# A change to a kernel

A Trainium2 kernel in raw Bass. Each change is traced through the code before it is run; then its result is given, and at the end why.

## The inputs

From the reference program:

~~~python
kernel_name = 'mk_decoder_preln_d4_seqx_r8_71f38a'
~~~

The reference program's inputs, by name, type and shape:

~~~text
x: float32 [32, 64, 128]
ctx_1024: float32 [32, 64, 128]
fside_BxS2_0: float32 [32, 64]
mask_BxS2_ff1: float32 [32, 64]
L0_attn_W: float32 [128, 384]
L0_attn_b: float32 [384]
L0_xattn_ig_kernel: float32 [384, 4]
L0_xattn_ig_bias: float32 [4]
L0_xattn_fg_kernel: float32 [384, 4]
L0_xattn_fg_bias: float32 [4]
L0_xattn_outnorm_weight: float32 [4, 32]
L0_ffn_clip_x: float32 [1]
L0_ffn_clip_down: float32 [1]
L0_ffn_w_gate: float32 [352, 128]
L0_ffn_w_up: float32 [352, 128]
L0_ffn_w_down: float32 [128, 352]
L1_attn_Wq: float32 [128, 128]
L1_attn_bq: float32 [128]
L1_attn_Wk: float32 [128, 128]
L1_attn_bk: float32 [128]
L1_attn_Wv: float32 [128, 128]
L1_attn_bv: float32 [128]
L1_attn_Wo: float32 [128, 128]
L1_attn_bo: float32 [128]
L1_attn_gamma: float32 [16]
L1_xattn_Wq: float32 [128, 128]
L1_xattn_Wk: float32 [128, 32]
L1_xattn_Wv: float32 [128, 32]
L1_xattn_Wo: float32 [128, 128]
L1_xattn_time_bias_weight: float32 []
L1_ffn_ln1_w: float32 [128]
L1_ffn_ln1_b: float32 [128]
L1_ffn_ln2_w: float32 [128]
L1_ffn_ln2_b: float32 [128]
L1_ffn_conv_w: float32 [128, 1, 3]
L1_ffn_attn_w: float32 [128, 384]
L1_ffn_proj_w: float32 [128, 128]
L1_ffn_router_w: float32 [128, 4]
L1_ffn_expert_wv: float32 [4, 128, 1024]
L1_ffn_expert_proj: float32 [4, 512, 128]
L2_attn_W_qkv: float32 [128, 384]
L2_xattn_W: float32 [128, 256]
L2_xattn_b: float32 [128]
L2_ffn_centroids: float32 [8, 128]
L2_ffn_W1: float32 [8, 128, 512]
L2_ffn_b1: float32 [8, 512]
L2_ffn_W2: float32 [8, 512, 128]
L2_ffn_b2: float32 [8, 128]
L3_attn_W_in: float32 [3072, 128]
L3_attn_b_in: float32 [3072]
L3_attn_W_out: float32 [128, 1024]
L3_attn_b_out: float32 [128]
L3_xattn_W_v: float32 [128, 128]
L3_xattn_b_v: float32 [128]
L3_xattn_W_k: float32 [128, 128]
L3_xattn_b_k: float32 [128]
L3_xattn_W_q: float32 [128, 128]
L3_xattn_b_q: float32 [128]
L3_xattn_W_o: float32 [128, 128]
L3_xattn_b_o: float32 [128]
L3_ffn_gate_w: float32 [64, 128]
L3_ffn_gate_b: float32 [64]
L3_ffn_expert_w: float32 [64, 128, 128]
L3_ffn_expert_b: float32 [64, 128]
~~~

## The kernel

This version passes the check below. Parts that the changes do not touch are left out, as marked.

~~~python
from contextlib import ExitStack
from itertools import zip_longest
import numpy as np
import concourse.bass as bass
from concourse import mybir
from concourse.alu_op_type import AluOpType as ALU
ACT = mybir.ActivationFunctionType
F32 = mybir.dt.float32
BF16 = mybir.dt.bfloat16
I32 = mybir.dt.int32
AX = mybir.AxisListType.X
RMAX = bass.bass_isa.ReduceOp.max
NSEQ, SEQ, D = 32, 64, 128
A_GROUPS = 2
HALVES = 2
P = 128
TILES = NSEQ * SEQ // P
# ... lines 18 to 22 left out
BPG = 2 * TPG
TOK = TPG * P
T2, B2, N2 = TPG // HALVES, BPG // HALVES, TOK // HALVES
# ... lines 26 to 36 left out
CONSTS = [("ident", 128), ("bd_causal", 128), ("causal", 64), ("tri01", 64), ("tri_bd", 128),
          ("blockones", 128), ("ones", 128), ("eye64", 64), ("headmask", 4), ("cos8", 8), ("sin8", 8),
          ("cosF", 64), ("sinF", 64), ("cosFq", 64), ("sinFq", 64), ("pos", 1), ("desc", 64),
          ("before", 128), ("row", 1), ("rowgroup", 4), ("rowgroup_q", 4)]
W_A = [("w0_qkv", 384), ("w0_gates", 24), ("fside", 16), ("mask", 16)]
W_D = [("w1q", 128), ("w1k", 128), ("w1v", 128), ("w1o", 128),
       ("x1q", 128), ("x1k", 128), ("x1v", 128), ("x1o", 128),
# ... lines 44 to 47 left out
VECS = [("b0q", 1), ("b0k", 1), ("b1q", 1), ("b1k", 1), ("ln1w", 1), ("ln1b", 1), ("ln2w", 1), ("ln2b", 1),
        ("conv", 3), ("b3q", 8), ("b3qs", 8), ("b3k", 8), ("b3ks", 8), ("b3xq", 1), ("b3xk", 1),
        ("b0v", 128), ("gate0b", 8), ("onw", 128), ("b1v", 64), ("b1o", 128), ("gamma", 16), ("x2bias", 128),
        ("b3v", 512), ("b3o", 128), ("b3xv", 64), ("b3xo", 128), ("gate3b", 64),
        ("clip_x", 1), ("clip_down", 1), ("tbw", 1)]
STEP0 = {"l1x": 0, "l1f": 4, "l3a": 0, "l3x": 4}
STAGE = {"l1a": "d1", "l1x": "d1", "l1f": "d1", "l3a": "d3", "l3x": "d3"}
STREAMS, PAIRS = 4, 2
# ... lines 56 to 62 stand in the diff
GROUPED = {"l1a": 0, "l1x": 1, "l1f": 2, "l3x": 0}
SC64 = 64.0 ** -0.5
N_NORMS = 4
SLOT_TILES1, SLOT_TILES2 = TILES + E1 - 1, 2 * TILES + E2 - 1
EXP1, EXP2 = 2 * DFF1 + 4 * D, DFF2 + 4 * D + 4
RING, AHEAD = 4, 2
PART_TILES = [slice(0, TILES // 2), slice(TILES // 2, TILES)]
EXPERTS, PICKS = {"m1": E1, "m2": E2}, {"m1": 1, "m2": 2}
def offsets(parts):
    at, out = 0, {}
# ... lines 73 to 78 left out
        self.sem, self.per, self.made = sem, per, 0
    def at(self, g, k):
        return g * self.per + (k + 1)
class Part:
    def __init__(self, sig, base, per):
        self.sig, self.sem, self.base, self.per = sig, sig.sem, base, per
# ... lines 85 to 90 left out
    def at(self, g, k):
        return self.base + g * self.per + (k + 1)
# ... lines 93 to 95 left out
    def did(self, ins, sig=None):
        sig = sig or self.sig
        ins.then_inc(sig.sem, 1)
        sig.made += 1
        self.last = (sig.sem, sig.made)
        return ins
    def sync(self):
        self.eng.wait_ge(*self.last)
class Work:
    def __init__(self, T, xg, xn, xnT, ctxT, qT, kT, soft, probsT, v_tm, t_a, bigD, oraw, vbd0, stats, mv, rstd, veps, mlw,
                 small, peak):
        self.T = T
        self.xg, self.xn, self.xnT, self.ctxT, self.qT, self.kT = xg, xn, xnT, ctxT, qT, kT
        self.soft, self.probsT, self.v_tm, self.t_a = soft, probsT, v_tm, t_a
        self.bigD, self.oraw, self.vbd0, self.mlw = bigD, oraw, vbd0, mlw
        self.stats, self.mv, self.rstd, self.veps, self.small, self.peak = stats, mv, rstd, veps, small, peak
# ... lines 112 to 125 left out
def first_tile(g, s):
    return round_of(g, s) * TPG + s % HALVES * T2
# ... lines 128 to 133 left out
class Banks:
    def __init__(self, filled, act_read, dve_read, psum):
        self.filled, self.read, self.psum = filled, {"act": act_read, "dve": dve_read}, psum
        self.next, self.claims = 0, [None] * BANKS
        self.fill_no, self.read_no, self.place, self.reader = {}, {}, {}, {}
# ... lines 139 to 141 left out
    def claim(self, pe, g, key, reader):
        while self.claims[self.next] is not None and self.claims[self.next] not in self.read_no:
            self.next = (self.next + 1) % BANKS
        before = self.claims[self.next]
        if before is not None:
# ... lines 147 to 150 left out
        self.reader[g, key] = reader
# ... lines 152 to 154 left out
    def fill(self, g, key, ins):
        reader, n = self.reader[g, key], self.stream(key)
        self.counts[reader][n] += 1
        self.read_no[g, key] = (reader, self.counts[reader][n])
# ... lines 159 to 161 left out
    def wait_read(self, eng, g, key):
        reader, k = self.read_no[g, key]
        eng.wait_ge(self.read[reader][self.stream(key)].sem, k)
    def take(self, eng, g, key):
        eng.wait_ge(self.filled.sem, self.fill_no[g, key])
        return self.bank(g, key)
    def done(self, own, g, key, ins):
        reader, k = self.read_no[g, key]
        own.did(ins, self.read[reader][self.stream(key)])
        assert self.read[reader][self.stream(key)].made == k, (g, key, k)
def build(nc, io, out, stop=99):
# ... lines 173 to 176 left out
    with ExitStack() as ctx:
# ... lines 178 to 190 left out
        C = {n: consts[:, o:o + k] for n, (o, k) in OC.items()}
# ... lines 192 to 202 left out
        xn = sb("xn", [P, TPG, D])
        xnT = sb("xnT", [P, TOK])
        ctxT = sb("ctxT", [P, TOK])
        region_a = sb("region_a", [P, 8192])
        region_b = sb("region_b", [P, 8192])
# ... lines 208 to 233 left out
        t_b = sb("t_b", [P, 3, TOK])
# ... lines 235 to 255 left out
        rstd = sb("rstd", [P, TPG])
# ... lines 257 to 265 left out
        bg1 = sb("bg1", [P, 4])
# ... lines 267 to 271 left out
        bigD = t_b[:, 0:2, :].rearrange("p a t -> p (a t)").rearrange("p (j n) -> p j n", j=TPG)
        ranks = t_b[:, 0:2, :].rearrange("p a (t e) -> p (a t) e", e=E3)
# ... lines 274 to 300 left out
        W0 = Work(TPG, xg=xg[:, :, :], xn=xn[:, :, :], xnT=xnT[:, :], ctxT=ctxT[:, :], qT=qT[:, :], kT=kT[:, :],
                  soft=soft[:, :, :], probsT=probsT[:, :, :], v_tm=v_tm, t_a=t_a[:, :, :], bigD=bigD, oraw=oraw,
                  vbd0=vbd0, stats=stats[:, :, :], mv=mv[:, :, :], rstd=rstd[:, :], veps=veps[:, :], mlw=mlw, small=small, peak=gm[:, 1:2])
        at = {"a": 2048, "b": BPG * 132, "c": 2048 + TPG * 132}
# ... lines 305 to 312 left out
        W1 = Work(TPG, xg=y_g, xn=in_tiles(room("a", 512)), soft=in_rows(room("a", 2048)), probsT=in_rows(room("a", 2048)),
# ... lines 314 to 317 left out
                  stats=sb("stats1", [P, TPG, 6]), mv=sb("mv1", [P, TPG, 2]), rstd=sb("rstd1", [P, TPG]),
                  veps=sb("veps1", [P, TPG]), mlw=mlw1, small=small_of[1], peak=gm[:, 7:8])
        WORK = [W0, W1]
        set0 = dict(xg=xg[:, :, :], xn=xn[:, :, :], xnT=xnT[:, :], ctxT=ctxT[:, :], qT=qT[:, :], kT=kT[:, :], soft=soft[:, :, :],
                    probsT=probsT[:, :, :], mT=mT[:, :, :], t_a=t_a[:, :, :], t_b=t_b[:, :, :], stats=stats[:, :, :], mv=mv[:, :, :],
                    rstd=rstd[:, :], veps=veps[:, :], y_g=y_g[:, :, :], oT=oT[:, :], vbd=vbd[:, :, :, :, :], hpad=hpad[:, :, :],
                    mx=mx[:, :, :], rs=rs[:, :, :], g4=g4[:, :, :], small=[small_of[i] for i in range(HALVES)])
        at.update({"a": 0, "b": 0, "c": 0})
        set1 = dict(xg=in_tiles(room("b", TOK)), xn=in_tiles(room("b", TOK)), xnT=room("b", TOK), qT=room("b", TOK), kT=room("b", TOK),
                    y_g=in_tiles(room("b", TOK)), oT=room("c", TOK))
        set1["small"] = [room("c", 256).rearrange("p (a k) -> p a k", a=8) for _ in range(HALVES)]
        set1.update(soft=in_rows(room("a", 4 * TOK)), probsT=in_rows(room("a", 4 * TOK)),
                    vbd=room("a", BPG * 144).rearrange("p (b q e d) -> p b q e d", b=BPG, q=8, e=2),
                    hpad=room("a", BPG * (SEQ + 2)).rearrange("p (s t) -> p s t", s=BPG))
        at.update({"b": 3648, "c": 1792})
        set1.update(ctxT=room("b", TOK), t_a=in_rows(room("b", 3 * TOK)), mT=in_rows(room("b", 4 * TOK)),
                    stats=room("b", 6 * TPG).rearrange("p (j k) -> p j k", j=TPG), mv=room("b", 2 * TPG).rearrange("p (j k) -> p j k", j=TPG),
                    rstd=room("b", TPG), veps=room("b", TPG), mx=room("b", 8 * TPG).rearrange("p (j k) -> p j k", j=TPG),
                    rs=room("b", 32 * HALVES).rearrange("p (i k) -> p i k", i=HALVES), g4=in_tiles(room("c", 256)), t_b=in_rows(room("c", 3 * TOK)))
        assert at["a"] <= 6144 and at["b"] <= 8192 and at["c"] <= 4096
        def half(s):
            M, i = (set0, set1)[s // HALVES], s % HALVES
            xg, xn, xnT, ctxT, qT, kT = (M[n] for n in ("xg", "xn", "xnT", "ctxT", "qT", "kT"))
            soft, probsT, mT, t_a, t_b, y_g, oT = (M[n] for n in ("soft", "probsT", "mT", "t_a", "t_b", "y_g", "oT"))
            stats, mv, rstd, veps, vbd, hpad = (M[n] for n in ("stats", "mv", "rstd", "veps", "vbd", "hpad"))
            mx, rs, g4 = (M[n] for n in ("mx", "rs", "g4"))
            T, B, N = slice(T2 * i, T2 * i + T2), slice(B2 * i, B2 * i + B2), slice(N2 * i, N2 * i + N2)
            def tiles(ap):
                return ap.rearrange("p (j e) -> p j e", j=T2)
            W = Work(T2, xg=xg[:, T, :], xn=xn[:, T, :], xnT=xnT[:, N], ctxT=ctxT[:, N], qT=qT[:, N], kT=kT[:, N],
                     soft=soft[:, T, :], probsT=probsT[:, T, :], v_tm=tiles(mT[:, 0, N]), t_a=t_a[:, :, N], bigD=None, oraw=None,
                     vbd0=None, stats=stats[:, T, :], mv=mv[:, T, :], rstd=rstd[:, T], veps=veps[:, T], mlw=None,
# ... lines 350 to 355 stand in the diff
            return W
        HALF = [half(s) for s in range(STREAMS)]
        def context_of(s):
            return ("ctxT_d", "ctxT_x")[s // HALVES]
        g_flat = g4[:, :, :].rearrange("p j e -> p (j e)")
        PT = STREAMS * T2
        W_PICK = Work(PT, xg=None, xn=None, xnT=None, ctxT=None, qT=None, kT=None, soft=None, probsT=None, v_tm=None,
                      t_a=g_flat.rearrange("p (a n) -> p a n", a=2), bigD=None, oraw=None, vbd0=None, stats=None, mv=None, rstd=None,
                      veps=None, mlw=None, small=mlw[:, 5:10, :], peak=None)
        W_PICK.logits, W_PICK.turned = g_flat[:, 0:64], g_flat[:, 64:128]
        W_PICK.gT = t_b[0:E2, 0:2, :]
# ... lines 367 to 372 left out
        def bc(ap, shape):
            return ap.to_broadcast(shape)
# ... lines 375 to 377 left out
        def stage(d, name, s):
            base = sum(ROUNDS[e] * SIGNALS[e][name] for e in SIGNALS if e < d)
            return Part(sig(("d_" + name, s), 0), base, SIGNALS[d][name])
        def norm_sig(ph, name):
            return sig(ph + "_" + name, N_NORMS) if ph[0] == "a" else stage(ph[0:2], name, int(ph[3:]))
# ... lines 383 to 397 left out
        def part_key(name, part, what):
            return 0, ((name, STREAMS), what, part)
        def all_scattered(eng, name, part):
            rows = {"m1": 0, "m2": TILES}[name] + PICKS[name] * PART_TILES[part].stop
            eng.wait_ge(scattered(), 16 * rows)
# ... lines 403 to 414 left out
        def _(pe):
# ... lines 416 to 425 left out
            def turn(B, g, key, src, reader="act", T=TPG):
                b = B.claim(pe, g, key, reader)
                for j in range(T):
                    src_j = src(j)
                    ins = tr(b[:, P * j:P * j + P], src_j)
                B.fill(g, key, ins)
            def norm_turn(B, g, key, xn_sig, n, W):
                def src(j):
# ... lines 434 to 436 left out
                    return W.xn[:, j, :]
                turn(B, g, key, src, T=W.T)
            def full(B, g, key, w, rhs, reader):
                b = B.claim(pe, g, key, reader)
                B.fill(g, key, mm(b[:, 0:rhs.shape[1]], w, rhs))
            def token_rows(B, g, key, lhs, rhs, n, reader="dve"):
                b = B.claim(pe, g, key, reader)
# ... lines 444 to 450 left out
            for i in range(2):
                pe.wait_ge(sig("setup_diag", 2).sem, i + 1)
                full(S_, 0, ("ct_rows", i), C["blockones"], t_a[:, i, :], "dve")
                full(S_, 0, ("mask_rows", i), C["blockones"], t_b[:, i, :], "dve")
# ... lines 455 to 468 left out
            def single_head(B, g, t, wqkv, n_ln, xn_sig, probs, W):
# ... lines 470 to 472 left out
                full(B, g, (t, "q"), wqkv[:, 0:D], W.xnT[:, :], "act")
                full(B, g, (t, "k"), wqkv[:, D:2 * D], W.xnT[:, :], "act")
# ... lines 475 to 482 left out
                turn(B, g, (t, "pT"), lambda j: W.soft[:, 0, P * j:P * j + P], T=W.T)
# ... lines 484 to 545 left out
            def xi_turn(q):
                pe.wait_ge(sig("b_xq", GROUPS).sem, q + 1)
                turn(B_, 0, ("xiT", q), lambda j: xn_all[:, TOK * q + P * j:TOK * q + P * j + P])
            xi_turn(0)
            for q in range(GROUPS):
                B_.wait_read(pe, 0, ("xiT", q))
                for c in range(NCH0):
                    for name, w, reader in (("gate", wgT, "act"), ("up", wuT, "dve")):
                        b = B_.claim(pe, 0, (name, q, c), reader)
# ... lines 555 to 583 left out
            def project_out(g, t, W, w):
                D_.wait_read(pe, g, (t, "o"))
                turn(D_, g, (t, "oT"), lambda j: W.o_tm[:, j, :], T=T2)
                yield
                D_.wait_read(pe, g, (t, "oT"))
# ... lines 589 to 596 stand in the diff
                def scores(i):
                    b = D_.claim(pe, g, (t, "s", i), "dve")
                    wait_grouped(g, (t, "q"), s, i)
                    for tt in range(2):
                        for e in range(2):
                            q = 2 * tt + e
                            ins = mm(b[64 * e:64 * e + 64, 256 * tt:256 * tt + 256], seq(W.grouped4[i], q),
                                     W.mT[:, :, SEQ * q:SEQ * q + SEQ])
                    D_.fill(g, (t, "s", i), ins)
                def probs_turn(i):
                    b = D_.claim(pe, g, (t, "pT", i), "act")
                    EX = stage(STAGE[t[0]], "exp", s)
# ... lines 609 to 624 left out
            def program_d1(g, s, W):
                XN = stage("d1", "xn", s)
                yield
                t = ("l1a", s)
                norm_turn(D_, g, (t, "xnT"), XN, 0, W)
                yield
# ... lines 631 to 637 stand in the diff
                    if n < 4:
                        b = D_.claim(pe, g, (t, "s", n), "dve")
                        wait_grouped(g, (t, "k"), s, n)
                        for q in range(4):
                            for e in range(2):
                                o = SEQ * q
                                ins = mm(b[64 * e:64 * e + 64, P * q:P * q + P], W.grouped4[n][:, o:o + SEQ],
# ... lines 645 to 653 left out
                wait_load(pe, context_of(s), g)
                full(D_, g, (t, "k"), C["x1k"], W.ctxT, "act")
                yield
                norm_turn(D_, g, (t, "xnT"), XN, 1, W)
# ... lines 658 to 664 stand in the diff
                yield
                yield
                t = ("l1f", s)
                norm_turn(D_, g, (t, "xnT"), XN, 2, W)
                yield
                READY = stage("d1", "ready", s)
                pe.wait_ge(READY.sem, READY.at(g, 0))
                b = D_.claim(pe, g, (t, "qk"), "dve")
                for j in range(T2):
                    ins = mm(b[:, 256 * j:256 * j + 256], tile(W.xnT, j), C["f1qk"])
                D_.fill(g, (t, "qk"), ins)
# ... lines 676 to 683 stand in the diff
                yield
                t = ("l1m", s)
                norm_turn(D_, g, (t, "xnT"), XN, 3, W)
                yield
            def program_d2(g, s, W):
                XN = stage("d2", "xn", s)
                yield
                yield from single_head(D_, g, ("l2a", s), C["w2_qkv"], 0, XN, stage("d2", "exp", s), W)
# ... lines 692 to 696 left out
                READY = stage("d2", "ready", s)
                pe.wait_ge(READY.sem, READY.at(g, 0))
                b = D_.claim(pe, g, (t, "out"), "dve")
                for j in range(T2):
# ... lines 701 to 707 left out
            def pick_experts(name, g):
                t, E = ("l1m" if name == "m1" else "l2m"), EXPERTS[name]
                b = D_.claim(pe, g, ((t, STREAMS), "logits"), "dve")
                for s in range(STREAMS):
                    D_.wait_read(pe, g, ((t, s), "xnT"))
                    for j in range(T2):
                        k = T2 * s + j
# ... lines 715 to 717 left out
            def expert_bias(g):
# ... lines 719 to 728 left out
                for i in range(2):
                    b = D_.claim(pe, g, (t, "bias", i), "dve")
# ... lines 731 to 733 left out
                    D_.fill(g, (t, "bias", i), ins)
                yield
            def program_d3(g, s, W):
                XN = stage("d3", "xn", s)
# ... lines 738 to 741 left out
                def heads8(hh):
                    t = ("l3a", s, hh)
                    for k, names in enumerate((("w3q", "w3qs"), ("w3k", "w3ks"))):
                        for c in range(4):
                            for i in range(2):
                                o = P * (4 * hh + c)
                                full(D_, g, (t, "p", k, c, i), C[names[i]][:, o:o + P], W.xnT, "dve")
                        yield
                    for i in range(T2):
# ... lines 751 to 758 left out
                    QK = stage("d3", "ready", s)
# ... lines 760 to 773 left out
                    for j in range(T2):
                        b = D_.claim(pe, g, (t, "pT", j), "act")
                        EX = stage("d3", "exp", s)
# ... lines 777 to 781 left out
                    for j in range(T2):
                        b = D_.claim(pe, g, (t, "o", j), "dve")
                        D_.wait_read(pe, g, (t, "pT", j))
                        D_.wait_read(pe, g, (t, "v", T2 - 1))
# ... lines 786 to 792 left out
                    for j in range(T2):
# ... lines 794 to 800 left out
                    D_.wait_read(pe, g, (t, "oT", T2 - 1))
                    for j in range(T2):
# ... lines 803 to 809 left out
                full(D_, g, (t, "k"), C["x3k"], W.ctxT, "act")
# ... lines 811 to 815 left out
                full(D_, g, (t, "q"), C["x3q"], W.xnT, "act")
# ... lines 817 to 819 left out
            def route(name, part):
                E, own = EXPERTS[name], PART_TILES[part]
                hot = counted[name][:, own, :]
                n = own.stop - own.start
                b = R_.claim(pe, *part_key(name, part, "count"), "dve")
                made = sig(name + "_hot", 0)
                pe.wait_ge(made.sem, part + 1)
# ... lines 827 to 835 left out
                pe.wait_ge(sig(name + "_table", 1).sem, part + 1)
# ... lines 837 to 919 left out
            R_.wait_read(pe, 0, ("bias", GROUPS - 1))
# ... lines 921 to 946 left out
        def _(act):
            def run(own, o, i, f=ACT.Copy, sig_=None, **k):
                own.did(nc.scalar.activation(o, i, f, **k), sig_)
            def evac(B, own, g, key, o, width=512, view=None, rows=slice(0, P), f=ACT.Identity, **k):
                b = B.take(act, g, key)[rows, 0:width]
                B.done(own, g, key, nc.scalar.activation(o, view(b) if view else b, f, **k))
            def masked(B, own, g, key, bias, W):
                b = B.take(act, g, key)
                for r in range(4):
                    ins = nc.scalar.activation(W.mT[:, r, :], b[:, 0:N2], ACT.Identity, scale=C["headmask"][:, r:r + 1],
                                               **({"bias": bias[:, r:r + 1]} if bias is not None else {}))
# ... lines 958 to 960 left out
            def exp_and_log(own, x, y, z, sig_):
                run(own, y, x, ACT.Exp)
                own.sync()
                run(own, z, y, ACT.Ln, sig_, bias=C_tiny)
            def grouped(own, g, key, scale, bias, s, W):
                b = D_.take(act, g, key)
                for i in range(4):
                    ins = nc.scalar.activation(W.grouped4[i], b[:, 0:N2], ACT.Identity, scale=scale[:, i:i + 1],
                                               **({"bias": bias[:, i:i + 1]} if bias is not None else {}))
                    if i < 3:
                        own.did(ins, stage(STAGE[key[0][0]], "rowgroup", s))
                D_.done(own, g, key, ins)
            def single_head(B, own, g, t, shift, exp, bq=None, bk=None, W=None, newton=False):
                evac(B, own, g, (t, "xnT"), W.xnT, P * W.T)
                yield
                evac(B, own, g, (t, "q"), W.qT, P * W.T, **({"bias": bq} if bq is not None else {}))
                evac(B, own, g, (t, "k"), W.kT, P * W.T, **({"bias": bk} if bk is not None else {}))
                yield
                act.wait_ge(shift.sem, shift.at(g, 0))
                if newton:
                    exp_and_log(own, W.soft[:, 0, :], W.soft[:, 1, :], W.soft[:, 2, :], exp)
                else:
                    run(own, W.soft[:, 0, 0:P * W.T], W.soft[:, 0, 0:P * W.T], ACT.Exp, exp)
# ... lines 984 to 989 left out
            run(own, gm[:, 4:5], C["clip_x"], ACT.Exp, scale=-1.0)
            run(own, gm[:, 5:6], C["clip_down"], ACT.Exp, sig("setup_clip", 1), scale=-1.0)
            T = sig("setup_tdiff", 2)
            for i in range(2):
                act.wait_ge(T.sem, T.at(0, i))
                run(own, tbias[:, 8 * i:8 * i + 8, :], tbias[:, 8 * i:8 * i + 8, :], ACT.Ln,
                    sig("setup_tlog", 2), bias=1.0)
            def program_a(own, g, s, W):
# ... lines 998 to 1007 left out
                run(own, W.mlw[:, 1, :], W.mlw[:, 0, :], ACT.Exp, scale=-1.0)
                own.sync()
                run(own, W.mlw[:, 2, :], W.mlw[:, 1, :], ACT.Ln, sig(("a_softplus", s), 1), bias=1.0)
# ... lines 1011 to 1023 left out
                run(own, W.mlw[:, 9, :], W.mlw[:, 8, :], ACT.Exp, sig(("a_expmax", s), 1), scale=-1.0)
                own.sync()
                for j in range(TPG):
                    run(own, W.bigD[:, j, :], W.soft[:, j, 256:512], ACT.Ln, sig(("a_dlog", s), 4), bias=C_tiny)
# ... lines 1028 to 1038 left out
            for q in range(GROUPS):
                if q > 0:
                    B_.take(act, 0, ("up", q - 1, NCH0 - 1))
                evac(B_, own, 0, ("xiT", q), xiT[:, :], bias=C_negmagic)
                if q == 0:
                    act.wait_ge(sig("b_scales", 1).sem, 1)
                for c in range(NCH0):
                    if q > 0:
                        B_.wait_read(act, 0, ("up", q - 1, c))
                    evac(B_, own, 0, ("gate", q, c), soft[0:FF0C, c, :], rows=slice(0, FF0C), f=ACT.Silu,
                         scale=wsc[0:FF0C, 8 + c:9 + c])
            own = Own(act, sig("act_done", 0))
            for q in range(GROUPS):
# ... lines 1052 to 1054 left out
                run(own, hi[:, :, :], h_all[:, :, TOK * q:TOK * q + TOK], ACT.Identity, sig("c_hi", GROUPS),
                    bias=C_negmagic[0:FF0C, :])
            def softmax_heads(own, g, t, s, W):
                d = STAGE[t[0]]
                SH, EX = stage(d, "shift", s), stage(d, "exp", s)
                for n in range(7):
                    if 2 <= n < 6:
                        evac(D_, own, g, (t, "pT", n - 2), W.probsT[:, n % 2, :])
                    if n < 4:
                        p = W.soft[:, n % 2, :]
                        if t[0] == "l3x":
                            D_.wait_read(act, g, (t, "s", n))
                            run(own, p, p, ACT.Exp, EX, scale=SC8)
                        else:
                            act.wait_ge(SH.sem, SH.at(g, STEP0[t[0]] + n))
                            run(own, p, p, ACT.Exp, EX)
                    yield
            def program_d1(own, g, s, W):
                yield
                t = ("l1a", s)
# ... lines 1075 to 1081 stand in the diff
                evac(D_, own, g, (t, "oT"), W.oT, N2)
                yield
                t = ("l1x", s)
                masked(D_, own, g, (t, "k"), None, W)
# ... lines 1086 to 1092 stand in the diff
                yield
                yield
                yield
                t = ("l1f", s)
                evac(D_, own, g, (t, "xnT"), W.hpad[:, :, 2:SEQ + 2], N2, view=lambda b: b.rearrange("p (s t) -> p s t", s=B2),
                     scale=C["ln1w"], bias=C["ln1b"])
# ... lines 1099 to 1105 stand in the diff
                yield
                yield
                t = ("l1m", s)
                evac(D_, own, g, (t, "xnT"), W.xnT, N2, scale=C["ln2w"], bias=C["ln2b"])
                yield
            def program_d2(own, g, s, W):
                yield
                yield from single_head(D_, own, g, ("l2a", s), stage("d2", "shift", s), stage("d2", "exp", s), W=W)
                yield
                yield
                evac(D_, own, g, (("l2x", s), "xnT"), W.xnT, N2)
# ... lines 1117 to 1119 left out
                evac(D_, own, g, (t, "xnT"), W.xnT, N2)
# ... lines 1121 to 1126 left out
            def expert_bias(own, g):
                for i in range(2):
                    evac(D_, own, g, (("l2m", STREAMS), "gT", i), W_PICK.gT[:, i, :], rows=slice(0, E2))
                yield
                yield
            def program_d3(own, g, s, W):
                yield
                evac(D_, own, g, (("l3a", s), "xnT"), W.xnT, N2)
                yield
                def heads8(hh):
# ... lines 1137 to 1140 left out
                    SH, EX = stage("d3", "shift", s), stage("d3", "exp", s)
# ... lines 1142 to 1145 left out
                    for j in range(T2):
# ... lines 1147 to 1149 left out
                    for j in range(T2):
# ... lines 1151 to 1157 left out
                evac(D_, own, g, (t, "xnT"), W.xnT, N2)
                yield
                grouped(own, g, (t, "q"), C["rowgroup"], bg3, s, W)
                yield
                yield from softmax_heads(own, g, t, s, W)
                evac(D_, own, g, (t, "oT"), W.oT, N2)
            def experts(own, name, tiles):
                def turned(k):
                    if name == "m1":
                        evac(R_, own, 0, (name, "xT", k), slotsT[k % RING], P, scale=C["ln2w"], bias=C["ln2b"])
                    else:
                        evac(R_, own, 0, (name, "xT", k), slotsT[k % RING], P)
                def up(k):
# ... lines 1171 to 1178 left out
                    for c in range(4):
                        o = DFF2 + 4 * D + c
                        ins = nc.scalar.activation(hidden[k % AHEAD][:, P * c:P * c + P], b[:, P * c:P * c + P], ACT.Gelu,
                                                   bias=exp_w[k % RING][:, o:o + 1])
# ... lines 1183 to 1206 left out
            four_streams(program_d1, "d1", "m1")
# ... lines 1208 to 1216 left out
            for q in range(GROUPS):
                evac(R_, own, 0, ("oneT", q), oneT[q], rows=slice(0, E3))
            for g in range(PASSES):
# ... lines 1220 to 1223 left out
                for q in range(QPP):
# ... lines 1225 to 1228 left out
                    evac(E_, own, g, ("y", q, 0), y_blocks[:, q, 0:512], rows=slice(0, BLOCK))
        @block.vector
        def _(dve):
            V = nc.vector
            def norm_stats(own, g, src, ph, W):
# ... lines 1234 to 1237 left out
                for j in range(W.T):
                    own.did(V.bn_aggr(W.mv[:, j, :], W.stats[:, j, :]), norm_sig(ph, "var") if j == W.T - 1 else None)
            def norm_scale(own, g, src, dst, ph, n_rstd, xn_sig, W):
                R = norm_sig(ph, "rstd")
                dve.wait_ge(R.sem, R.at(g, n_rstd))
                for j in range(W.T):
                    own.did(V.tensor_scalar(dst[:, j, :], src[:, j, :], W.mv[:, j, 0:1], W.rstd[:, j:j + 1],
# ... lines 1245 to 1261 left out
            def single_head(B, own, g, t, bv, dst, shift, exp, W, probs=None):
# ... lines 1263 to 1278 left out
                dve.wait_ge(exp.sem, exp.at(g, 0))
# ... lines 1280 to 1327 left out
            own.did(V.tensor_scalar(bg1[:, :], C["rowgroup"], C["b1k"], None, ALU.mult))
            own.did(V.tensor_scalar(bg3[:, :], C["rowgroup"], C["b3xq"], None, ALU.mult))
# ... lines 1330 to 1369 left out
            def program_a(own, g, s, W):
# ... lines 1371 to 1403 left out
                own.did(V.tensor_tensor(W.bigD[:, :, :].rearrange("p j (h t) -> p (j h) t", h=4),
                                        bc(C["eye64"].unsqueeze(1), [P, 16, SEQ]),
                                        bc(W.mlw[:, 5, :].unsqueeze(2), [P, 16, SEQ]), ALU.mult), sig(("a_wdiag", s), 1))
                yield
                def log_decay(j):
                    b = A_.take(dve, g, (t, "w", j))
                    sd = heads(W.soft[:, j, 0:256], 4)
                    A_.done(own, g, (t, "w", j), V.tensor_tensor(sd, heads(b[:, 0:256], 4), bc(C["causal"].unsqueeze(1), [P, 4, SEQ]), ALU.add))
# ... lines 1412 to 1414 left out
                    own.did(V.tensor_tensor(sd, sd, bc(W.mlw[:, 6, 4 * j:4 * j + 4].unsqueeze(2), [P, 4, SEQ]), ALU.subtract),
# ... lines 1416 to 1433 left out
                def per_head(i):
                    return bc(W.mlw[:, i, :].unsqueeze(2), [P, 16, 32])
# ... lines 1436 to 1456 left out
                own.did(V.tensor_tensor(heads(W.t_a[:, 0, :], 4), heads(W.t_a[:, 0, :], 4), bc(C["onw"].unsqueeze(1), [P, TPG, D]), ALU.mult))
# ... lines 1458 to 1469 left out
                norm_scale(own, g, W.xg, W.xn, ph, 3, XN, W)
                own.sync()
                own.did(V.tensor_reduce(W.peak, W.xn[:, :, :].rearrange("p j d -> p (j d)"), AX, ALU.max, apply_absolute_value=True))
                own.did(V.tensor_copy(xn_all[:, bass.ds((g * A_GROUPS + s) * TOK, TOK)], W.xn[:, :, :].rearrange("p j d -> p (j d)")))
# ... lines 1474 to 1524 left out
            for q in range(GROUPS):
# ... lines 1526 to 1529 left out
                C_.done(own, 0, ("down", q), V.scalar_tensor_tensor(y, heads(b, TPG), gm[:, 2:3], bc(wdsB[:, :].unsqueeze(1), [P, TPG, D]),
# ... lines 1531 to 1535 left out
            def values(own, g, t, W, bias):
# ... lines 1537 to 1539 left out
                for e in range(2):
                    r = slice(64 * e, 64 * e + 64)
                    o = W.vbd[r, :, :, e, 0:8]
                    i = b[r, 0:N2].rearrange("p (s q d) -> p s q d", s=B2, q=8)
                    if bias is None:
                        ins = V.tensor_copy(o, i)
                    else:
                        ins = V.tensor_tensor(o, i, bc(bias[r, :].rearrange("p (q d) -> p q d", q=8).unsqueeze(1), [64, B2, 8, 8]), ALU.add)
# ... lines 1548 to 1553 stand in the diff
                dst = heads(W.o_tm.rearrange("p t d -> p (t d)"), 32)
                if t[0] == "l1a":
                    dve.wait_ge(sig("decay_ready", 1).sem, 1)
                    own.did(V.tensor_copy(W.rs.rearrange("p (t h) -> p t h", t=2), bc(decay[:, :].unsqueeze(1), [P, 2, 16])))
                else:
                    own.did(V.reciprocal(W.rs, o[:, :, 8]))
                own.sync()
                D_.done(own, g, (t, "o"), V.tensor_tensor(dst, o[:, :, 0:8], bc(W.rs.unsqueeze(2), [P, 32, 8]), ALU.mult))
            def add_out(own, g, key, dst):
                b = D_.take(dve, g, key)
                D_.done(own, g, key, V.tensor_tensor(dst, dst, heads(b[:, 0:N2], T2), ALU.add))
                own.sync()
            def add_bias(own, dst, bias):
                own.sync()
                own.did(V.tensor_tensor(dst, dst, bc(bias.unsqueeze(1), [P, T2, D]), ALU.add))
                own.sync()
            def soft_step(own, g, key, s, slot, p, mask, W):
                b = D_.take(dve, g, key).rearrange("p (t h k) -> p t h k", t=2, h=4)
                m = W.mx[:, slot, :].rearrange("p (t h) -> p t h", t=2)
                if mask is None:
                    own.did(V.tensor_reduce(m, b, AX, ALU.max))
                    own.sync()
                    D_.done(own, g, key, V.tensor_tensor(p, b, bc(m.unsqueeze(3), [P, 2, 4, SEQ]), ALU.subtract))
# ... lines 1577 to 1579 left out
                d = STAGE[key[0][0]]
                own.did(V.tensor_reduce(m, p, AX, ALU.max), stage(d, "max", s))
            causal2 = bc(C["causal"].unsqueeze(1).unsqueeze(1), [P, 2, 4, SEQ])
# ... lines 1583 to 1590 left out
            def program_d1(own, g, s, W):
                XN = stage("d1", "xn", s)
                ph = "d1_%d" % s
                tiles = slice(first_tile(g, s), first_tile(g, s) + T2)
                norm_stats(own, g, x_all[:, tiles, :], ph, W)
                own.did(V.tensor_copy(W.xg, x_all[:, tiles, :]))
                own.sync()
                yield
# ... lines 1599 to 1604 stand in the diff
                for n in range(5):
                    if n < 4:
                        b = D_.take(dve, g, (t, "s", n))
                        D_.done(own, g, (t, "s", n), V.tensor_tensor(heads(W.probsT[:, n % 2, :], 8), heads(b, 8),
                                                                  bc(C["tri01"].unsqueeze(1), [P, 8, SEQ]), ALU.mult))
# ... lines 1610 to 1612 left out
                yield
                add_out(own, g, (t, "out"), W.xg)
                norm_stats(own, g, W.xg, ph, W)
                yield
                t = ("l1x", s)
# ... lines 1618 to 1623 stand in the diff
                yield
                add_out(own, g, (t, "out"), W.xg)
                norm_stats(own, g, W.xg, ph, W)
                yield
# ... lines 1628 to 1632 left out
                norm_scale(own, g, W.y_g, W.xn, ph, 3, XN, W)
# ... lines 1634 to 1641 left out
                own.did(V.scalar_tensor_tensor(xs, W.hpad[:, :, 2:SEQ + 2], conv[:, 2:3], xs, ALU.mult, ALU.add), stage("d1", "ready", s))
                b = D_.take(dve, g, (t, "qk"))
                src = b.rearrange("p (j h d) -> p j h d", j=2, h=32)
                dst = W.t_b[:, 0:2, :].rearrange("p j (h d) -> p j h d", h=32)
                tmp = W.t_a[:, 0:2, :].rearrange("p j (h d) -> p j h d", h=32)
                for j in range(T2):
                    def table(name, a, z):
                        return bc(C[name][:, a:z].unsqueeze(1), [P, 32, z - a])
# ... lines 1650 to 1652 left out
                    if j < T2 - 1:
                        own.did(ins)
                D_.done(own, g, (t, "qk"), ins)
                own.sync()
# ... lines 1657 to 1662 stand in the diff
                add_out(own, g, (t, "out"), W.y_g)
                norm_stats(own, g, W.y_g, ph, W)
                yield
                t = ("l1m", s)
# ... lines 1667 to 1669 left out
            def program_d2(own, g, s, W):
                XN = stage("d2", "xn", s)
                ph = "d2_%d" % s
                tiles = slice(first_tile(g, s), first_tile(g, s) + T2)
# ... lines 1674 to 1679 left out
                norm_scale(own, g, W.xg, W.xn, ph, 0, XN, W)
# ... lines 1681 to 1683 left out
                own.did(V.tensor_scalar(heads(W.t_a[:, 0, :], B2), bc(W.small[:, 5, 0:B2].unsqueeze(2), [P, B2, SEQ]), 1.0 / SEQ,
                                        None, ALU.mult), stage("d2", "ready", s))
                yield
                yield from single_head(D_, own, g, ("l2a", s), None, W.xg, stage("d2", "shift", s), stage("d2", "exp", s), W)
                norm_stats(own, g, W.xg, ph, W)
                yield
                norm_scale(own, g, W.xg, W.xn, ph, 1, XN, W)
# ... lines 1691 to 1693 left out
                D_.done(own, g, (("l2x", s), "out"), V.tensor_tensor(x_all[:, tiles, :], W.xg, heads(b[:, 0:N2], T2), ALU.add))
# ... lines 1695 to 1729 left out
            def expert_shares(own, g):
# ... lines 1731 to 1739 left out
                own.did(V.tensor_tensor(share, share, bc(part_of.unsqueeze(2), [P, PT, E2]), ALU.mult), sig("m2_shares", 1))
                own.sync()
            def expert_bias(own, g):
                yield
                for i in range(2):
                    b = D_.take(dve, g, (("l2m", STREAMS), "bias", i))
                    xs = x_all[:, PT * g + TPG * i:PT * g + TPG * i + TPG, :]
                    D_.done(own, g, (("l2m", STREAMS), "bias", i), V.tensor_tensor(xs, xs, heads(b, TPG), ALU.add))
                own.sync()
                yield
            def program_d3(own, g, s, W):
                XN = stage("d3", "xn", s)
                ph = "d3_%d" % s
                tiles = bass.ds(g * TPG + s * T2, T2)
                if s == 0:
                    wait_gathered(dve, "m2", g)
                for y, gate in zip((y_first, y_second), gate_of):
                    for j in range(T2):
                        k = TPG * g + T2 * s + j
                        own.did(V.scalar_tensor_tensor(W.xg[:, j, :], y[:, k, :], gate[:, k:k + 1],
                                                       x_all[:, k, :] if gate is gate_of[0] else W.xg[:, j, :], ALU.mult, ALU.add))
# ... lines 1761 to 1763 left out
                norm_scale(own, g, W.xg, W.xn, ph, 0, XN, W)
                add_bias(own, W.xg, C["b3o"])
                yield
                QK = stage("d3", "ready", s)
                def heads8(hh):
                    t = ("l3a", s, hh)
                    for k, names in enumerate((("b3q", "b3qs"), ("b3k", "b3ks"))):
                        for c in range(4):
# ... lines 1772 to 1774 left out
                            for i, (buf, table) in enumerate(((W.t_a, "sinF" if k else "sinFq"), (W.t_b, "cosF" if k else "cosFq"))):
                                b = D_.take(dve, g, (t, "p", k, c, i))
                                D_.done(own, g, (t, "p", k, c, i), V.scalar_tensor_tensor(
                                    heads(buf[:, n % 3, :], B2), heads(b[:, 0:N2], B2), C[names[i]][:, 4 * hh + c:4 * hh + c + 1],
                                    bc(C[table].unsqueeze(1), [P, B2, SEQ]), ALU.add, ALU.mult))
# ... lines 1780 to 1782 left out
                    for i in range(T2):
                        b = D_.take(dve, g, (t, "v", i))
                        for e in range(2):
                            r = slice(64 * e, 64 * e + 64)
                            bias = C["b3v"][r, 256 * hh:256 * hh + 256].rearrange("p (q d) -> p q d", q=4)
                            ins = V.tensor_tensor(W.vbd3[r, 2 * i:2 * i + 2, :, e, :],
                                                  b[r, :].rearrange("p (s q d) -> p s q d", s=2, q=4),
                                                  bc(bias.unsqueeze(1), [64, 2, 4, 64]), ALU.add)
# ... lines 1791 to 1797 left out
                    EX = stage("d3", "exp", s)
                    dve.wait_ge(EX.sem, EX.at(g, 2 * hh + 1))
                    for j in range(T2):
# ... lines 1801 to 1827 left out
            def route(own, name, part):
# ... lines 1829 to 1832 left out
                seen, blocks, shift, moved, more, ends, nb = (route_s[:, i, 0:E] for i in (2, 3, 4, 5, 6, 7, 8))
# ... lines 1834 to 2020 left out
                R_.done(own, 0, ("bias", q), V.tensor_tensor(xs, xs, heads(b, TPG), ALU.add))
# ... lines 2022 to 2033 left out
        def _(pool):
# ... lines 2035 to 2040 left out
                own.did(G.tensor_tensor(W.rstd[:, :], W.veps[:, :], neghalf[:, 0:W.T], ALU.pow), norm_sig(ph, "rstd"))
# ... lines 2042 to 2083 left out
                    own.did(G.tensor_tensor(p, p, bc(m.unsqueeze(3), [P, 2, 4, SEQ]), ALU.subtract), stage(d, "shift", s))
# ... lines 2085 to 2131 left out
            def scatter(name, part, lead, pace):
                yield from pause(lead)
                picks = PICKS[name]
                rows = [rows_of(slot) for slot in slots_of[name]]
                pool.wait_ge(sig(name + "_slots", 0).sem, picks * (part + 1))
# ... lines 2137 to 2143 left out
            def gather(name, groups, tiles, pace):
# ... lines 2145 to 2147 left out
                rows = [rows_of(slot) for slot in slots_of[name]]
# ... lines 2149 to 2197 left out
        def _(sp):
# ... lines 2199 to 2207 left out
            def experts(name, tiles, width, table):
                rows = {}
# ... lines 2210 to 2433 left out
~~~

## The check

Each version is built for the chip and then run in the instruction-level simulator with its race detector on. The run must end, and the outputs must be finite and agree with the reference within bounds. A version can fail by a data race, a semaphore race, a deadlock, NaN or inf, wrong values, a read of memory that it has not written, or a refusal by the build. The simulator fills memory that was never written with NaN and refuses most reads of bytes that still belong to an earlier tile. The race detector takes semaphore waits and drains, with what follows from them, as order. Queue order serves between TensorE's matmuls and transposes, except in the row-tile case below; on another engine it does not order a compute instruction's write after an earlier compute instruction's read, whatever the distance. It also counts as data races, when nothing orders them, two engines on one PSUM bank and 32-partition quadrant, reads included; two matmuls from different row tiles of one tiling mode into one bank and quadrant; and two Pool instructions in which different Q7 cores both read or both write the same 16 partitions, the cores being counted from each operand's start partition. A wait on an engine's compute instruction covers its earlier compute instructions. Most reads of SBUF or PSUM bytes last written under another tensor's name are refused, padding included.

## Change 1, to the kernel above

~~~diff
--- before.py
+++ after.py
@@ -56,7 +56,7 @@
 ROUNDS = {"d1": PAIRS, "d2": PAIRS, "d3": GROUPS}
 ROUND_STEPS = {"d1": 36, "d2": 8}
 PICK_STEPS = {"m1": 1, "m2": 2}
-SIGNALS = {"d1": {"xn": 8, "var": 5, "rstd": 5, "max": 8, "shift": 8, "exp": 8, "rowgroup": 9, "ready": 2},
+SIGNALS = {"d1": {"xn": 8, "var": 5, "rstd": 5, "max": 8, "shift": 8, "exp": 8, "rowgroup": 3, "ready": 2},
            "d2": {"xn": 6, "var": 3, "rstd": 3, "max": 0, "shift": 1, "exp": 1, "rowgroup": 0, "ready": 1},
            "d3": {"xn": 4, "var": 2, "rstd": 2, "max": 4, "shift": 4, "exp": 8, "rowgroup": 3, "ready": 16}}
 LAG = 0
@@ -350,6 +350,7 @@
                      small=M["small"][i], peak=None)
             W.y_g, W.oT, W.t_b, W.mT, W.vbd, W.hpad = y_g[:, T, :], oT[:, N], t_b[:, :, N], mT[:, :, N], vbd[:, B], hpad[:, B, :]
             W.mx, W.rs, W.g4 = mx[:, T, :], rs[:, i, :], g4[:, T, :]
+            W.grouped3 = t_b[:, 0:3, N]
             W.grouped4 = [t_b[:, 0, N], t_b[:, 1, N], t_b[:, 2, N], qT[:, N]]
             W.o_tm = tiles(t_a[:, 2, N])
             W.acts, W.o3, W.oT3, W.qk3, W.vbd3 = acts[:, :, :, N], o3[:, T, :], oT3[:, :, N], qk3[:, :, :, N], vbd3[:, B]
@@ -589,8 +590,11 @@
                 token_rows(D_, g, (t, "out"), W.oT, w, D)
             def wait_grouped(g, key, s, i):
                 if i < 3:
-                    RG = stage(STAGE[key[0][0]], "rowgroup", s)
-                    pe.wait_ge(RG.sem, RG.at(g, 3 * GROUPED[key[0][0]] + i))
+                    d, n = STAGE[key[0][0]], GROUPED[key[0][0]]
+                    RG = stage(d, "rowgroup", s)
+                    pe.wait_ge(RG.sem, RG.at(g, n if d == "d1" else i))
+                    if d == "d1" and i == 0:
+                        D_.wait_read(pe, g, (key[0], "q" if key[1] == "k" else "k"))
                 else:
                     D_.wait_read(pe, g, key)
             def softmax_heads(g, t, s, W):
@@ -631,7 +635,7 @@
                 D_.wait_read(pe, g, (t, "xnT"))
                 wait_load(pe, "wd")
                 full(D_, g, (t, "q"), C["w1q"], W.xnT, "act")
-                full(D_, g, (t, "k"), C["w1k"], W.xnT, "act")
+                full(D_, g, (t, "k"), C["w1k"], W.xnT, "dve")
                 values(g, t, W, W.xnT, C["w1v"])
                 yield
                 for n in range(5):
@@ -658,7 +662,7 @@
                 yield
                 values(g, t, W, W.ctxT, C["x1v"])
                 D_.wait_read(pe, g, (t, "xnT"))
-                full(D_, g, (t, "q"), C["x1q"], W.xnT, "act")
+                full(D_, g, (t, "q"), C["x1q"], W.xnT, "dve")
                 yield
                 yield from softmax_heads(g, t, s, W)
                 yield from project_out(g, t, W, C["x1o"])
@@ -676,8 +680,8 @@
                 yield
                 values(g, t, W, W.xnT, C["f1v"])
                 pe.wait_ge(READY.sem, READY.at(g, 1))
-                for i, name in ((1, "k"), (0, "q")):
-                    turn(D_, g, (t, name), lambda j: W.t_b[:, j, P * i:P * i + P], T=T2)
+                for i, name, reader in ((1, "k", "act"), (0, "q", "dve")):
+                    turn(D_, g, (t, name), lambda j: W.t_b[:, j, P * i:P * i + P], reader, T=T2)
                 yield
                 yield from softmax_heads(g, t, s, W)
                 yield from project_out(g, t, W, C["f1o"])
@@ -1075,7 +1079,6 @@
                 evac(D_, own, g, (t, "xnT"), W.xnT, N2)
                 yield
                 masked(D_, own, g, (t, "q"), bm1, W)
-                grouped(own, g, (t, "k"), C["rowgroup"], bg1, s, W)
                 yield
                 for n in range(5):
                     yield
@@ -1086,7 +1089,6 @@
                 yield
                 evac(D_, own, g, (t, "xnT"), W.xnT, N2)
                 yield
-                grouped(own, g, (t, "q"), C["rowgroup_q"], None, s, W)
                 yield
                 yield from softmax_heads(own, g, t, s, W)
                 evac(D_, own, g, (t, "oT"), W.oT, N2)
@@ -1099,7 +1101,6 @@
                 yield
                 yield
                 masked(D_, own, g, (t, "k"), None, W)
-                grouped(own, g, (t, "q"), C["rowgroup_q"], None, s, W)
                 yield
                 yield from softmax_heads(own, g, t, s, W)
                 evac(D_, own, g, (t, "oT"), W.oT, N2)
@@ -1548,6 +1549,17 @@
                     if e == 0:
                         own.did(ins)
                 D_.done(own, g, (t, "v"), ins)
+            def grouped(own, g, key, scale, bias, s, W):
+                b = D_.take(dve, g, key)[:, 0:N2].unsqueeze(1)
+                for o, i, n in ((W.grouped3, 0, 3), (W.grouped4[3].unsqueeze(1), 3, 1)):
+                    part, rows = bc(b, [P, n, N2]), bc(scale[:, i:i + n].unsqueeze(2), [P, n, N2])
+                    if bias is None:
+                        ins = V.tensor_tensor(o, part, rows, ALU.mult)
+                    else:
+                        ins = V.scalar_tensor_tensor(o, part, bias, rows, ALU.add, ALU.mult)
+                    if n == 3:
+                        own.did(ins, stage(STAGE[key[0][0]], "rowgroup", s))
+                D_.done(own, g, key, ins)
             def head_out(own, g, t, W):
                 b = D_.take(dve, g, (t, "o"))
                 o = b[:, 0:288].rearrange("p (h d) -> p h d", h=32)
@@ -1599,6 +1611,7 @@
                 t = ("l1a", s)
                 norm_scale(own, g, W.xg, W.xn, ph, 0, XN, W)
                 yield
+                grouped(own, g, (t, "k"), C["rowgroup"], C["b1k"], s, W)
                 values(own, g, t, W, C["b1v"])
                 add_bias(own, W.xg, C["b1o"])
                 yield
@@ -1618,6 +1631,7 @@
                 norm_scale(own, g, W.xg, W.xn, ph, 1, XN, W)
                 yield
                 values(own, g, t, W, None)
+                grouped(own, g, (t, "q"), C["rowgroup_q"], None, s, W)
                 yield
                 mask = bc(tbias[:, tiles, :].unsqueeze(2), [P, 2, 4, SEQ])
                 yield from softmax_heads(own, g, t, s, W, mask)
@@ -1657,6 +1671,7 @@
                 own.did(V.tensor_tensor(W.t_b[:, 0:2, :], W.t_b[:, 0:2, :], W.t_a[:, 0:2, :], ALU.add), stage("d1", "ready", s))
                 yield
                 values(own, g, t, W, None)
+                grouped(own, g, (t, "q"), C["rowgroup_q"], None, s, W)
                 yield
                 yield from softmax_heads(own, g, t, s, W, causal2)
                 yield
~~~

### Trace

1. The hunks, in diff order.
- `SIGNALS["d1"]["rowgroup"]` goes from 9 to 3: increments per round on `("d_rowgroup", s)`.
- `W.grouped3 = t_b[:, 0:3, N]`: a joint view of the first three `grouped4` buffers.
- `wait_grouped`: new d1 index, and a wait on the partner projection.
- PE `l1a` k, `l1x` q, `l1f` q: reader becomes `"dve"`.
- Act: three `grouped` calls leave `program_d1`.
- DVE: a new `grouped` (one 3-row and one 1-row instruction), called in `l1a`, `l1x` and `l1f`.

2. Semaphore numbers. DVE `grouped` increments rowgroup once, in the trip with `n == 3`. Three calls per round give 3, and `ROUNDS["d1"]` is 2, so d1 makes 6 per stream. `Part.at` is `base + g * per + (k + 1)`. At g=0 the waits are l1a 1, l1x 2, l1f 3; at g=1 they are 4, 5, 6. For d3 the base is 2·3 + 2·0 = 6, and Act's unchanged `grouped` makes 3 per round. The first d3 round waits for 7, 8, 9 with index `i`, and `GROUPED["l3x"]` was 0, so that index is unchanged. All counts agree.

3. Does one semaphore incremented by DVE in d1 and by Act in d3 make a semaphore race? Act's first d3 increment follows `D_.take` of the l3x q. That PE fill follows the xnT transpose of a norm which DVE scaled in d3, after its d1 instructions. All six DVE increments therefore precede Act's through semaphore waits. In the other direction, the d1 waits stand earlier in the PE stream than the fill that releases Act in d3. Closed.

4. `Own.last` could go wrong, since `made` is counted while the code is emitted and the Act block is emitted before DVE's. `Part`'s handling of `made` is left out. In both versions of `grouped` the rowgroup `did` is followed by `D_.done`, which resets `last` to the bank-read semaphore before any `sync`. A misleading rowgroup total is never waited on here. The `assert` in `done` concerns only the read semaphore.

5. Order of DVE reads per stream. `done` asserts `made == k`, so the PE fill order for reader `dve` must match the DVE order.
- l1a: PE fills q (act), k (dve), v. DVE runs `grouped` k, then `values`. Matches.
- l1x: PE runs `values`, then q (dve). DVE runs `values`, then `grouped`. Matches.
- l1f: PE fills qk, then v, then k (act), then q (dve). DVE takes qk, v, q. The loop tuple gives k `"act"` and q `"dve"`. Matches.

Act's sequence loses exactly those keys; `masked` takes l1a q, l1x k and l1f k, all still filled for `act`.

6. Could the steps stall? In l1a the new call stands after the `yield` that already preceded `values`, which is PE's step with q, k, v. In l1x and l1f it stands beside `values` before the next yield, matching PE's `full` and `turn`. In l1f PE needs `READY.at(g, 1)`, incremented by DVE's `t_b` addition before its yield, so DVE does not wait on itself. Within a step PE's q turn does not depend on a later DVE instruction of that stream. Act's removed calls leave its yields in place. No cycle is visible.

7. Is `mT` still ready for the scores? Before, Act's `masked` preceded `grouped` on Act, so a rowgroup wait covered both. Now RG in d1 counts only DVE work, and in l1a and l1f it does not cover `masked`. The added line `D_.wait_read(pe, g, (key[0], "q" if key[1] == "k" else "k"))` waits for q in l1a and for k in l1x and l1f: precisely the masked keys, all filled earlier, so `read_no` has them. It runs only at `i == 0`, but PE issues scores 1 to 3 after that wait, so they inherit it.

8. Is each grouped buffer complete before PE reads it? Scores 0 to 2 read `t_b` rows 0 to 2, written by the single instruction whose completion increments RG. Score 3 reads `qT`, and `D_.wait_read(pe, g, key)` waits on `D_.done`, attached to the instruction that writes `qT`. The bank is reusable only after that same increment, which also covers the first instruction's read.

9. Writes over older readers. In l1f the PE transposes read `t_b[:, 0]` and `t_b[:, 1]`, and DVE then overwrites rows 0 to 2. DVE first takes q, turned after k; the Trainium skill, on the tensor engine, states that matmuls complete in program order, so that fill implies both reads ended. The chain DVE `ready` → PE → fill → DVE also orders DVE's earlier reads and writes of `t_b`, which queue order alone would not do. In l1a and l1x the previous scores precede the new projection's fill on PE, so `t_b` and `qT` are free. The next l1f rope write of `t_b` follows `take` of qk, after the l1x scores in PE order.

10. What about earlier-phase users of these bytes (`bigD` in `t_b`, set1 regions)? Act's visible ones precede its d1 xnT evacuation, which PE waits for before filling k, which DVE takes. DVE's own precede the d1 syncs. Pool's earlier work precedes the rstd that `norm_scale` waits for. Later, d2's Act write of `qT` takes a PE fill that follows the d1 scores, themselves behind DVE's write. Full allocation lines are left out; nothing printed breaks this.

11. Operands. `b` is [P,1,N2] broadcast to [P,n,N2]; `scale[:, i:i+n].unsqueeze(2)` is [P,n,1] broadcast likewise; outputs are [P,3,N2] and [P,1,N2]. `t_b` has three rows in both sets. Each instruction has one PSUM tensor and one SBUF tensor. The Trainium skill's PSUM page allows VectorE at most one PSUM tensor input and does not count pointer scalars, so `C["b1k"]` is legal. All start at partition 0. The form with a PSUM tensor, a [P,1] scalar and a broadcast SBUF tensor also appears in the "down" evacuation.

12. Values. Act computed `rowgroup*b + rowgroup*b1k`, with `bg1` that product. DVE computes `(b + b1k) * rowgroup`, equal up to rounding. l1x and l1f use `rowgroup_q` without bias, as before. `C["b1k"]` was already read on DVE when `bg1` was built.

13. PSUM conflicts: each fill of a bank has one reader, and the changed reader tags agree with the engine that evacuates. Of the k and q fills Act reads only its own; a reader takes a bank only after its fill, and the bank is reusable only after that reader's increment, so no two engines meet in one bank unordered.

14. Weighing. The riskiest new access is PE reading Act's `mT` beside DVE's grouped rows, now on two engines; the `D_.wait_read` on the partner key closes it. The overwrite of `t_b` in l1f is closed by the take of q. Counts, fill order and shapes agree. The forecast is a pass, with residual risk in the left-out bookkeeping.

Verdict before the run: it passes the check (chance of passing: 90 in 100).

### Result

The version passed the check. It also gave the right result on a Trainium2 chip.

## Why change 1 passed

A near version failed with a data race:

~~~text
RaceCondition: Single-core race (core 0)
READ(region_b) without proper synchronization with prior op WRITE(region_b) which is Activation instruction #165, but this READ is only synchronized with Activation instructions through #164.
Prior Instruction I-9489 : ACT Activation wait:S[psum_filled]>=171 out=[dt.float32@region_b_set+5952:[[8192, 128], [1, 256]]] in=[dt.float32@psum_set+1024:[[4096, 128], [1, 256]], dt.float32@bm1_set:[[4, 128], [1, 1]], dt.float32@consts_set+832:[[1310, 128], [1, 1]], 0] func=ActivationFunctionType.Identity  update:S[act_done]++1
[cut]
~~~

From that version to this one:

~~~diff
--- before.py
+++ after.py
@@ -594,4 +594,6 @@
                     RG = stage(d, "rowgroup", s)
                     pe.wait_ge(RG.sem, RG.at(g, n if d == "d1" else i))
+                    if d == "d1" and i == 0:
+                        D_.wait_read(pe, g, (key[0], "q" if key[1] == "k" else "k"))
                 else:
                     D_.wait_read(pe, g, key)
~~~

In d1 the change moves `grouped` from Act to DVE, while `masked`, which writes `W.mT`, stays on Act. In l1x and l1f the PE `scores(i)` reads both `seq(W.grouped4[i], q)` and `W.mT`; the l1a loop calls the same `wait_grouped` and reads `W.grouped4[n]`, with its other operand in left-out lines. Before the change, one rowgroup wait covered both, because Act ran `masked` before `grouped`. That order came from Act alone. Now rowgroup in d1 counts only DVE work, and in l1a and l1f it says nothing about the `masked` write of `mT`.

`D_.wait_read(pe, g, (key[0], "q" if key[1] == "k" else "k"))` supplies the missing order. It waits for the partner projection, which is the masked key: q in l1a, k in l1x and l1f. It runs at `i == 0`, before any score.

The near version lacks exactly those two lines. Its message names I-9489, an Act write with `bm1_set` as bias and `consts_set+832` as scale. The `CONSTS` widths before `headmask` sum to 832, so this is `masked` at r=0, in l1a. `region_b_set+5952` is `mT` row 0 in the second half of `set1`: 3648+512+1536+256. The message does not name the reader. The repair adds only a wait on PE before the scores, so the read is on PE or follows from it; the l1a score matmul fits, though its second operand is not printed. The rule is the check's: only waits and drains order engines. No run shows the near version on a chip.

The trace in hindsight. The forecast was right, and step 7 decided it: it asked whether `mT` is still ready once rowgroup counts only DVE work, and named the added `wait_read`. The near run confirms it. Rechecked counts hold: base 6, l1x and l1f waits 2 and 3, d3 waits 7, 8, 9.



Step 7's full coverage of `masked` rests partly on left-out lines, where its last `done` and the second operand of the l1a score matmul stand. Step 4 leans on the left-out part of `Part`, and step 10 on unseen users of `t_b` and `qT`. The simulator pass settles that no race was reported there, and the chip gave the right result.

To carry over. When one of two producers on the same engine moves to another engine, check whether a consumer's single wait covered both, and look for a wait on the producer that stayed behind.
